# A change to a kernel

A Trainium2 kernel in raw Bass. Each change is traced through the code before it is run; then its result is given, and at the end why.

## The kernel

This version passes the check below. Parts that the changes do not touch are left out, as marked.

~~~python
from contextlib import ExitStack
import concourse.bass as bass
from concourse import mybir
F32 = mybir.dt.float32
F32R = mybir.dt.float32r
I32 = mybir.dt.int32
ALU = mybir.AluOpType
ACT = mybir.ActivationFunctionType
AX = mybir.AxisListType
P = 128
NB, C, D = 64, 64, 1024
KC = D // P
NW = 16
E0, R0 = 8, 16
E1, R1 = 16, 64
# ... lines 16 to 18 left out
GB = 4
GR = GB * C
GT = GR // P
NG = NB // GB
XRING = 6
NS = NG // 2
GS = 2 * GT
PAIRS_MAX = (NB + NW) // 2
SLOTS = 2 * PAIRS_MAX + 16
# ... lines 28 to 31 left out
TOK = NB * C
NX = 2 * TOK // P + E1
FIRST = 8
# ... lines 35 to 39 left out
DRING = 4
FRING = 4
HRING = 8
# ... lines 43 to 49 left out
T_ALONE = T_PLAN + NW + 1
T_BATCH = T_ALONE + SLOTS // 2
T_END = T_BATCH + NB
# ... lines 53 to 60 left out
    def __init__(self, engine, sem, value=0):
        self.engine, self.sem, self.value = engine, sem, value
# ... lines 63 to 70 left out
def build(nc, xT, id0, id1, w0, p0T, rb0, b0T, w1T, baseT, q1T, bias1, out):
# ... lines 72 to 77 left out
    with ctx:
        def sem(name):
            return ctx.enter_context(nc.semaphore(name))
# ... lines 81 to 92 left out
        experts = w[:, :, :, :].rearrange("p a k d -> p (a k d)")
        ident = sb(ctx, "ident", [P, P])
        before = sb(ctx, "before", [P, P], F32R)
# ... lines 96 to 110 left out
        etab = sb(ctx, "etab", [1, NX], I32)
        with ExitStack() as s:
# ... lines 113 to 115 left out
            w0tab = sb(s, "w0tab", [P, NW * C])
            w0blk = [sb(s, f"w0blk{i}", [P, GT, P]) for i in range(2)]
            zsb = sb(s, "zsb", [P, GT, Z0])
            hw0 = sb(s, "hw0", [P, GS, E0 * R0])
# ... lines 120 to 128 left out
        with ExitStack() as s:
            held = [sb(s, f"held{i}", [P, D]) for i in range(HELD)]
            dl = [sb(s, f"dl{i}", [P, D]) for i in range(DRING)]
# ... lines 132 to 145 left out
        with ExitStack() as s:
            b0_hi = sb(s, "b0_hi", [P, D], F32R)
            b0_lo = sb(s, "b0_lo", [P, D], F32R)
            h0_hi = sb(s, "h0_hi", [P, 2 * GR], F32R)
            h0_lo = sb(s, "h0_lo", [P, 2 * GR], F32R)
# ... lines 151 to 157 left out
        with ExitStack() as s:
            lg = sb(s, "lg", [P, NT, E1])
            rt = sb(s, "rt", [P, 6, NT, E1])
            hot = sb(s, "hot", [P, NT, E1], F32R)
            hot_sum = sb(s, "hot_sum", [P, E1], F32R)
            etab_f = sb(s, "etab_f", [1, NX])
            rv = sb(s, "rv", [P, 9, NT])
            ev = sb(s, "ev", [P, 5, E1])
        with ExitStack() as s:
            hwn = [sb(s, f"hwn{i}", [P, Z2]) for i in range(HRING)]
            hwh = sb(s, "hwh", [P, 2, 2, P], F32R)
            hwl = sb(s, "hwl", [P, 2, 2, P], F32R)
        def kept_home(t):
            return held[t - FAR] if FAR <= t < FAR + HELD else nat[t % 2]
        psum = ctx.enter_context(nc.psum_tensor("psum", [P, 8 * 512], F32))
        def bank(i, n=1):
            return psum[:, i * 512:(i + n) * 512]
        z_ps = bank(0)[:, 0:GT * Z0].rearrange("p (m z) -> p m z", m=GT)
# ... lines 176 to 183 stand in the diff
        rbias_in = sem("rbias_in")
        b0_in = sem("b0_in")
        xg_first = [sem(f"xg_first{i}") for i in range(2)]
        id1_in = sem("id1_in")
        w0_in = sem("w0_in")
# ... lines 189 to 192 left out
        iota_done = sem("iota_done")
        ident_done = sem("ident_done")
        index_chain = sem("index_chain")
        gate_chain = sem("gate_chain")
# ... lines 197 to 202 stand in the diff
        blk_zero = sem("blk_zero")
        blk_ready = sem("blk_ready")
        z_done = sem("z_done")
        z_copied = sem("z_copied")
# ... lines 207 to 211 left out
        h0_hi_done = sem("h0_hi_done")
        h0_lo_done = sem("h0_lo_done")
        o_done = sem("o_done")
# ... lines 215 to 256 left out
        hwn_in = [sem(f"hwn_in{i}") for i in range(HRING)]
        hwT_done = sem("hwT_done")
        hwh_done = sem("hwh_done")
        hwl_done = sem("hwl_done")
        x_done = sem("x_done")
        dl_dve = sem("dl_dve")
        dl_act = sem("dl_act")
        dl_out = [sem(f"dl_out{i}") for i in range(DRING)]
# ... lines 265 to 293 left out
        m_f = idx[0:NB, 352:352 + SLOTS]
        r_f = idx[0:NW, 448:448 + NW + 1]
        g_f = idx[0:NW, 480:480 + NW + 2]
        rows_f = idx[0:1, 512:512 + T_END]
# ... lines 298 to 323 left out
        fill_ps = bank(6)[0:1, 320:320 + SLOTS]
        home_ps = bank(6)[0:NB, 416:416 + NW + 2]
        batch_ps = bank(6)[0:1, 440:440 + NB]
        block = ctx.enter_context(nc.Block())
        def w_used(e):
            return e.value_load(table[0:1, T_USED:T_USED + 1], min_val=1, max_val=NW)
        def start_of(e, u):
            return e.value_load(table[0:1, bass.ds(T_START + u, 1)], min_val=0, max_val=PAIRS_MAX)
        def xp_of(j, total, ks, b=slice(0, 2)):
            return xp[:, bass.ds(slot_of(j, total), 1), b, ks, :].rearrange("p a b i c -> p (a b) i c")
        def alone(e, j):
            return e.value_load(table[0:1, bass.ds(T_ALONE + j, 1)], min_val=0, max_val=1)
        def slot_of(j, total):
            return (j + total) % 2
        def yps_of(j, total, h):
            return psum[:, bass.ds((slot_of(j, total) * 2 + 3 + h) * 512, 512)]
        def plan_of(e, u):
            w = e.value_load(table[0:1, bass.ds(T_PLAN + u, 1)], min_val=0, max_val=(1 << 14) - 1)
# ... lines 342 to 345 left out
        def _(sp):
            def load_x(g, slot):
                sp.dma_start(xg[slot][:, :, :], xT[bass.ds(g, 1), :, :, :].rearrange("g p i r -> p (g i) r")
                             ).then_inc(xg_in[slot], 16)
            for q in range(2):
# ... lines 351 to 356 stand in the diff
                load_x(g, g)
            sp.dma_start(q1raw[:, :, :], q1T).then_inc(const_in, 16)
            sp.dma_start(bias[:, :], bias1).then_inc(const_in, 16)
            for g in range(4, XRING):
                load_x(g, g)
            def store_x(g):
                sp.wait_ge(x1_added, 4 * g + 4)
                sp.dma_start(x1s[g * GB:(g + 1) * GB, :, :].rearrange("b p (i c) -> p b i c", c=C),
                             x1g[g % 2][:, :, :, :]).then_inc(x1_out[g % 2], 16)
            for g in range(NG):
                store_x(g)
                if g + XRING < NG:
                    load_x(g + XRING, g % XRING)
            for s in range(2):
                sp.wait_ge(x1_out[s], 16 + 16 * (NG // 2))
            sp.wait_ge(table_ready, 1)
            used = w_used(sp)
            total = start_of(sp, used)
            def load_pair(j):
                for h in range(2):
                    b = sp.value_load(table[0:1, bass.ds(T_LOAD + 2 * j + h, 1)], min_val=0, max_val=2 * NB + SLOTS - 1)
                    sp.dma_start(xp[:, bass.ds(slot_of(j, total), 1), h, :, :].rearrange("p a i c -> p (a i) c"),
                                 acts[bass.ds(b, 1), :, :].rearrange("b p (i c) -> p (b i) c", c=C)
                                 ).then_inc(xp_in, 16)
            def store_pair(j):
# ... lines 382 to 388 left out
                for h in range(2):
                    sp.dma_start(rhs[bass.ds(home[h], 1), :, :].rearrange("b c z -> (b c) z"),
                                 rhl[h * C:(h + 1) * C, :]).then_inc(rh_out, 16)
# ... lines 392 to 397 left out
            sp.dma_start(rawb[:, 1, :], baseT[0, :, HALF:D]).then_inc(rawb_in, 16)
# ... lines 399 to 441 left out
            for s in range(NX):
                sp.wait_ge(dl_dve, s + 1)
                sp.wait_ge(dl_act, s + 1)
                sp.dma_start(dls[s * P:(s + 1) * P, :], dl[s % DRING][:, :]).then_inc(dl_out[s % DRING], 16)
# ... lines 446 to 449 left out
            sp.wait_ge(x_done, 2 * NX)
# ... lines 451 to 499 left out
        def _(pool):
# ... lines 501 to 513 left out
            pool.memset(ident[:, :], 0.0).then_inc(ident_done, 1)
# ... lines 515 to 524 left out
            pool.wait_ge(w0_in, 16 * 3)
            def w0_block(g, slot):
                for m in range(GT):
                    for h in range(2):
                        a = pool.value_load(ids0[0:1, bass.ds(g * GB + m * 2 + h, 1)], min_val=0, max_val=NW - 1)
                        last = pool.tensor_copy(w0blk[slot][h * C:(h + 1) * C, m, h * C:(h + 1) * C],
                                                w0tab[h * C:(h + 1) * C, bass.ds(a * C, C)])
                        last.then_inc(blk_ready, 1)
# ... lines 533 to 540 left out
            pool.wait_ge(table_ready, 1)
# ... lines 542 to 551 left out
            pool.wait_ge(const_split, 2)
            pool.wait_ge(x1_added, 4 * (2 * XRING))
            for h in range(2):
# ... lines 555 to 557 left out
                pool.dma_start(xp[:, bass.ds(slot_of(0, total), 1), h, :, :].rearrange("p a i c -> p (a i) c"),
                               x1s[bass.ds(b, 1), :, :].rearrange("b p (i c) -> p (b i) c", c=C)).then_inc(xp_first, 16)
            for s in range(2):
                pool.wait_ge(x1_out[s], 16 + 16 * (NG // 2))
# ... lines 562 to 568 left out
            for s in range(NX):
                if s >= HRING:
                    pool.wait_ge(hwT_done, (s - HRING) // 2 + 1)
                pool.indirect_dma_start(
                    hwn[s % HRING][:, :], None, rhs[0:NB, :, :].rearrange("b c z -> (b c) z"),
                    bass.IndirectOffsetOnAxis(ap=rows[:, s:s + 1], axis=0)).then_inc(hwn_in[s % HRING], 16)
            for a in range(DRING):
                pool.wait_ge(dl_out[a], 16 * ((NX + DRING - 1 - a) // DRING))
            for f in range(NT):
# ... lines 578 to 580 left out
                for k, g in enumerate((ga, gb)):
                    pool.indirect_dma_start(
                        g[f % FRING][:, :], None, dls[:, :],
                        bass.IndirectOffsetOnAxis(ap=slots[:, k * NT + t:k * NT + t + 1], axis=0)
                    ).then_inc(g_in[f % FRING], 16)
        @block.scalar
        def _(act):
            act.dma_start(id_i, id1.rearrange("(b a) -> b a", a=1)).then_inc(id1_in, 16)
# ... lines 589 to 597 stand in the diff
            def z_copy(g):
                act.wait_ge(z_done, g + 1)
                act.activation(zsb[:, :, :], z_ps, ACT.Copy).then_inc(z_copied, 1)
            def two_groups(n):
# ... lines 602 to 622 stand in the diff
                    act.wait_ge(xp_first, 32)
                else:
                    act.wait_ge(xp_in, 32 * j)
                act.activation(xp_hi[:, ks, :].rearrange("p i (b c) -> p b i c", b=2), xp_of(j, total, ks),
                               ACT.Copy).then_inc(xp_hi_done, 1)
            def y_copy(j, alone):
                act.wait_ge(yT_done, 2 * j + 2)
                if alone:
                    for h in range(2):
                        last = act.activation(yp[0:C, h * 512:(h + 1) * 512], yps_of(j, total, h)[C:P, :], ACT.Copy)
                    last.then_inc(yp_act, 1)
                else:
                    act.activation(yp[:, 0:512], yps_of(j, total, 0), ACT.Copy).then_inc(yp_act, 1)
            def y_turned(v):
                for half in range(2):
                    ks = slice(half * KC // 2, (half + 1) * KC // 2)
# ... lines 639 to 641 left out
                    act.activation(yq_hi[:, ks, :], bank(half).rearrange("p (i r) -> p i r", r=P), ACT.Copy
# ... lines 643 to 650 left out
            def base_high(j):
                with act.If(j < PARTS):
# ... lines 653 to 656 left out
                    act.activation(part, home, ACT.Copy).then_inc(base_hi_done, 1)
            def rh_part(v):
                act.wait_ge(rh_done, v + 2)
                act.wait_ge(rhl_ready, 2 * v + 1)
                act.activation(rht[:, :], rh_ps[:, Z1:2 * Z1], ACT.Copy).then_inc(rht_ready, 1)
            def step(j, lone, u_next=None):
                def w_chunks(chunks):
                    if u_next is not None:
                        for i in chunks:
                            act.wait_ge(mm_done, KC * j + i + 1)
                            act.wait_ge(raw_in[i], 16 * u_next + 16)
                            act.activation(w_hi[:, i, :], raw[:, i, :], ACT.Copy).then_inc(w_hi_done, 1)
# ... lines 669 to 683 left out
            act.wait_ge(table_ready, 1)
            act.wait_ge(const_split, 2)
# ... lines 686 to 689 left out
            for s in range(2):
                act.wait_ge(x1_out[s], 16 + 16 * (NG // 2))
# ... lines 692 to 699 left out
            def y_high(t, q):
# ... lines 701 to 706 left out
                ks = slice(2 * q, 2 * q + 2)
                act.activation(xp_hi[:, ks, :].rearrange("p i (b c) -> p b i c", b=2), xp[:, t % 2, :, ks, :], ACT.Copy
                               ).then_inc(yh_done, 1)
            def keep(t):
# ... lines 711 to 714 left out
                for h in range(2):
                    act.activation(home[:, h * 512:(h + 1) * 512], bank(3 + 2 * (t % 2) + h), ACT.Copy
                                   ).then_inc(kept_done, 1)
            def expert_high(i):
                act.wait_ge(raw_in[i], used * 16 + 16)
                for h in range(2):
                    ps, e = slice(h * R1, (h + 1) * R1), 2 * i + h
                    act.activation(experts[ps, e * D:(e + 1) * D], raw[ps, i, :], ACT.Copy).then_inc(exp_hi_done, 1)
            def hw_high(m):
# ... lines 724 to 730 stand in the diff
            expert_high(1)
            for q in range(4):
                y_high(1, q)
                expert_high(2 + q)
            act.wait_ge(yT_out, total * 32 + 64)
            keep(0)
            expert_high(6)
# ... lines 738 to 743 stand in the diff
                    act.wait_ge(shift1, 1)
# ... lines 745 to 756 stand in the diff
                    if n % 4 == 3:
                        y_high(t + 1, n // 4)
                    if n == 15:
                        keep(t)
            def x1_biased(f):
                act.wait_ge(x1t_in[f % FRING], 32 * (f // FRING) + 32)
                x = x1t[f % FRING]
                for i in range(KC):
                    last = act.activation(x[:, :, i, :], x[:, :, i, :], ACT.Identity, bias=bias[:, i:i + 1])
                last.then_inc(x1b_done, 1)
# ... lines 767 to 777 left out
        def _(dve):
# ... lines 779 to 798 left out
            def index_2():
# ... lines 800 to 815 left out
                link(ts(pos_f, pos_f, 2.0, -1.0, ALU.mult, ALU.add))
# ... lines 817 to 821 left out
                link(ts(part16_f, part_f[0:NW, :], float(NW), None, ALU.subtract))
                ts(g_f, iota_f[0:NW, 0:NW + 2], pos_f, None, ALU.is_gt).then_inc(idx_dve, 1)
            def index_3():
# ... lines 825 to 829 left out
                link(tt(home_f, home_f, q_f, ALU.add))
# ... lines 831 to 833 left out
                link(dve.scalar_tensor_tensor(out=slot_f, in0=first_f, scalar=2.0, in1=q_f,
                                              op0=ALU.mult, op1=ALU.add))
                link(ts(later_f, q_f, 0.0, None, ALU.is_gt))
# ... lines 837 to 845 stand in the diff
                    link(dve.scalar_tensor_tensor(out=plan, in0=more, scalar=64.0, in1=value,
                                                  op0=ALU.mult, op1=ALU.add))
                link(ts(last_f, iota_f[0:1, 1:NW + 2], rows_f[:, T_USED:T_PLAN], 8192.0, ALU.is_equal, ALU.mult))
# ... lines 849 to 859 stand in the diff
                link(ts(slot_iota, slot_iota, float(NB), None, ALU.add))
                link(tt(slot_iota, slot_iota, m_f[0:1, :], ALU.mult))
                link(tt(rows_f[:, T_LOAD:T_STORE], rows_f[:, T_LOAD:T_STORE], slot_iota, ALU.add))
                dve.tensor_copy(table[0:1, :], rows_f).then_inc(table_ready, 1)
            def second_layer_constants():
                link(ts(desc1[:, :], iota_f[:, 0:E1], -1.0, float(E1), ALU.mult, ALU.add))
                link(dve.tensor_copy(iota[:, :], iota_i))
                link(ts(tok[:, :], iota_f[:, 0:NT], float(P), part_f, ALU.mult, ALU.add))
                link(ts(tok[:, :], tok[:, :], 1.0, None, ALU.add))
# ... lines 869 to 871 left out
                tt(q2[:, :, Z1:2 * Z1], q1raw[:, :, :], q2[:, :, 0:Z1].bitcast(F32), ALU.subtract
                   ).then_inc(const_split, 1)
            def gates(link, n, desc, shift_sem, exp_sem, turn, eps):
# ... lines 875 to 878 left out
                tt(sh, lg, bcast(mx, 2, n), ALU.subtract).then_inc(shift_sem, 1)
# ... lines 880 to 889 left out
                link(tt(oh2, oh1, oh2, ALU.add))
# ... lines 891 to 893 left out
                if eps:
                    link(dve.reduce_sum(zz, e, AX.X))
                    link(dve.scalar_tensor_tensor(out=s, in0=zz, scalar=eps, in1=s, op0=ALU.mult, op1=ALU.add))
# ... lines 897 to 900 left out
            def gates0(n):
                ln = Chain(dve, gate_chain, n * CH0)
                dve.wait_ge(yz_done, 2 * n + 2)
                for k in range(2):
                    ln(tt(sm[:, 2, k * GT:(k + 1) * GT, 0:E0], yz_ps[k][:, :, 0:E0], bcast(rbias[:, :], 1, GT), ALU.add))
                w = gates(ln, E0, desc0, shift0, exp0, n + 1, None)
                assert ln.value == (n + 1) * CH0
                for m in range(GS):
# ... lines 909 to 917 stand in the diff
                    dve.wait_ge(x1_out[g % 2], (g - g % 2) * 8 + 16)
                for q in (2 * part, 2 * part + 1):
                    dve.wait_ge(o_done, 4 * g + q + 1)
                    ks = slice(2 * q, 2 * q + 2)
                    tt(x1g[g % 2][:, :, ks, :].rearrange("p b i c -> p i b c"),
                       bank(3 + q).rearrange("p (i b c) -> p i b c", i=2, b=GB),
                       x[:, ks, :].rearrange("p i (b c) -> p i b c", b=GB), ALU.add).then_inc(x1_added, 1)
            def w_low(n, i):
                dve.wait_ge(w_hi_done, n * KC + i + 1)
                tt(w_lo[:, i, :], raw[:, i, :], w_hi[:, i, :].bitcast(F32), ALU.subtract).then_inc(w_lo_done, 1)
            index_0()
            for m in range(GS):
                link(ts(desc0[:, m, :], iota_f[:, 0:E0], -1.0, float(E0), ALU.mult, ALU.add))
# ... lines 931 to 956 stand in the diff
                with dve.If(one > 0):
                    dve.wait_ge(xp_hi_done, 2 * j + half + 1)
                    tt(xp_hi[:, ks, C:P], xp_of(j, total, ks, slice(0, 1)).rearrange("p b i c -> p (b i) c"),
                       xp_hi[:, ks, 0:C].bitcast(F32),
                       ALU.subtract).then_inc(xp_lo_done, 1)
                with dve.Else():
                    dve.wait_ge(xp_hi_done, 2 * j + half + 1)
                    tt(xp_lo[:, ks, :].rearrange("p i (b c) -> p b i c", b=2), xp_of(j, total, ks),
                       xp_hi[:, ks, :].bitcast(F32).rearrange("p i (b c) -> p b i c", b=2), ALU.subtract
                       ).then_inc(xp_lo_done, 1)
            def y_copy(j, alone):
                if alone:
                    dve.wait_ge(yp_act, j + 2)
                    for h in range(2):
                        hs = slice(h * 512, (h + 1) * 512)
                        last = tt(yp[0:C, hs], yps_of(j, total, h)[0:C, :], yp[0:C, hs], ALU.add)
                    last.then_inc(yp_dve, 1)
# ... lines 974 to 977 left out
            def y_turned(v, half):
                ks = slice(half * KC // 2, (half + 1) * KC // 2)
                dve.wait_ge(yq_hi_done, 2 * v + half + 1)
                tt(yq_lo[:, ks, :], bank(half).rearrange("p (i r) -> p i r", r=P), yq_hi[:, ks, :].bitcast(F32),
                   ALU.subtract).then_inc(yq_lo_done, 1)
            def base_low(j):
                with dve.If(j < PARTS):
# ... lines 985 to 989 left out
                    tt(low, home, high.bitcast(F32), ALU.subtract).then_inc(base_lo_done, 1)
            def rh_sum(v):
                dve.wait_ge(rht_ready, v + 1)
                dve.wait_ge(rh_out, 32 * v + 32)
                tt(rhl[:, 0:2 * R1].rearrange("p (a r) -> p a r", a=2), bcast(rh_ps[:, 0:R1], 1, 2),
                   bcast(rht[:, 0:R1], 1, 2), ALU.add).then_inc(rhl_ready, 1)
                tt(rhl[:, 2 * R1:Z2], rh_ps[:, R1:Z1], rht[:, R1:Z1], ALU.add).then_inc(rhl_ready, 1)
# ... lines 997 to 1016 left out
            dve.wait_ge(table_ready, 1)
# ... lines 1018 to 1022 left out
            for s in range(2):
                dve.wait_ge(x1_out[s], 16 + 16 * (NG // 2))
# ... lines 1025 to 1039 left out
            def expert_low(i):
                for h in range(2):
                    ps, other, e = slice(h * R1, (h + 1) * R1), slice((1 - h) * R1, (2 - h) * R1), 2 * i + h
                    dve.wait_ge(exp_hi_done, e + 1)
                    tt(experts[other, e * D:(e + 1) * D], raw[ps, i, :], experts[ps, e * D:(e + 1) * D].bitcast(F32),
                       ALU.subtract).then_inc(exp_lo_done, 1)
            rl = Chain(dve, route_chain)
# ... lines 1047 to 1051 left out
            def choose_first():
                dve.wait_ge(lg_in, 16)
                rl(dve.reduce_max(mx, lg[:, :, :], AX.X))
                tt(sh, lg[:, :, :], bcast(mx, 2, E1), ALU.subtract).then_inc(shift1, 1)
# ... lines 1056 to 1100 left out
            def tile_of_rows():
                rl(tt(hot_a[:, :, :], bcast(iota[:, 0:NX], 1, 2 * NT), bcast(place_f[:, 0, :], 2, NX), ALU.is_equal))
                for k in range(2):
                    ks = slice(k * NT, (k + 1) * NT)
                    tt(hot_a[:, ks, :], hot_a[:, ks, :].bitcast(F32), bcast(tok[:, :], 2, NX), ALU.mult
# ... lines 1106 to 1111 left out
            def slot_rows():
                spread = rt[:, 2, 0:NX // E1, :].rearrange("p t e -> p (t e)")
                dve.wait_ge(hot_b_used, 8)
                found = bank(7)[:, 0:NX]
                rl(ts(spread, found, 0.0, tok[:, 0:1], ALU.is_equal, ALU.mult))
                dve.scalar_tensor_tensor(out=rows[:, :], in0=found, scalar=-1.0, in1=spread, op0=ALU.add, op1=ALU.add
                                         ).then_inc(rows_done, 1)
            def expert_past(h):
                n = NX // 2
                past = rt[0:1, 0:2, :, :].rearrange("p a t e -> p (a t e)")[:, 0:n * E1].rearrange(
                    "p (s e) -> p s e", e=E1)
                if h == 0:
                    rl(tt(upto, off, tiles, ALU.add))
# ... lines 1125 to 1135 stand in the diff
            expert_low(1)
            for q in range(4):
                y_low(1, q)
                expert_low(2 + q)
# ... lines 1140 to 1162 left out
                if n in (3, 5):
                    expert_past((n - 3) // 2)
                if n % 2 == 1:
                    y_low(7, n // 2)
# ... lines 1167 to 1179 stand in the diff
                    if n % 4 == 3:
                        y_low(t + 1, n // 4)
            def add_experts(f):
                t = ORDER[f]
                a = f % FRING
                dve.wait_ge(g_in[a], 32 * (f // FRING) + 32)
                if t < KEPT:
# ... lines 1187 to 1194 left out
                    dve.scalar_tensor_tensor(out=fin[a][:, :], in0=ga[a][:, :], scalar=g1[:, t:t + 1], in1=base,
                                             op0=ALU.mult, op1=ALU.add).then_inc(n1_done, 1)
                    dve.wait_ge(n1_done, sum(i < KEPT for i in ORDER[:f + 1]))
                elif t == NT - 1:
                    dve.wait_ge(ft_done, 2 * (f - FRING) + 2)
                    for h in range(2):
# ... lines 1201 to 1206 left out
                        dve.scalar_tensor_tensor(out=fin[a][:, hs], in0=gb[a][:, hs], scalar=g2[:, t:t + 1],
                                                 in1=fin[a][:, hs], op0=ALU.mult, op1=ALU.add).then_inc(n2_done, 1)
# ... lines 1209 to 1219 left out
                dve.scalar_tensor_tensor(out=fin[a][:, :], in0=gb[a][:, :], scalar=g2[:, t:t + 1], in1=fin[a][:, :],
                                         op0=ALU.mult, op1=ALU.add).then_inc(n2_done, 1)
            def finish(f):
                dve.wait_ge(x1b_done, f + 1)
                for h in range(2):
# ... lines 1225 to 1227 left out
                    tt(x, turned(f, h).rearrange("p (i b c) -> p i b c", b=2, c=C), x, ALU.add).then_inc(out_ready, 1)
# ... lines 1229 to 1241 left out
        def _(pe):
            mm = pe.matmul
            def index_sums(n):
                pe.wait_ge(idx_dve, n)
                if n == 1:
                    last = mm(prefix_ps, before_f, hot_f, start=True, stop=True)
                elif n == 2:
                    mm(npb_ps, ones_f, hot_even_f, start=True, stop=True)
                    mm(npc_ps, hot_f, even_f, start=True, stop=True)
                    last = mm(nseq_ps, hot_f, ones_f[:, 0:1], start=True, stop=True)
                elif n == 3:
                    mm(pos_ps, hotT_f, pos_f, start=True, stop=True)
                    mm(start_ps, npw_f, g_f, start=True, stop=True)
                    mm(odd_ps, hotT_f, odd_f, start=True, stop=True)
                    last = mm(home_ps, nsw_f, g_f, start=True, stop=True)
                else:
                    mm(rows_ps[:, T_LOAD:T_STORE], part_f[0:NB, :], m_f, start=True, stop=True)
                    mm(rows_ps[:, T_STORE:T_ADAPTER], home_f, m_f, start=True, stop=True)
                    mm(rows_ps[:, T_ADAPTER:T_START], part16_f, r_f, start=True, stop=True)
                    mm(rows_ps[:, T_START:T_ODD], np_f, g_f, start=True, stop=True)
                    mm(rows_ps[:, T_ODD:T_USED], odd_f, r_f, start=True, stop=True)
                    mm(rows_ps[:, T_USED:T_PLAN], used_f, ones_f[0:NW, 0:1], start=True, stop=True)
                    mm(fill_ps, ones_f[:, 0:1], m_f, start=True, stop=True)
                    last = mm(batch_ps, part_f[0:NB, :], home_hot_f, start=True, stop=True)
                last.then_inc(idx_pe, 1)
# ... lines 1267 to 1270 left out
            def z_of(g, m):
                slot = g % XRING
                if m == 0:
                    pe.wait_ge(xg_in[slot], g // XRING * 16 + (16 if slot else 0))
                    pe.wait_ge(z_copied, g)
                for i in range(KC):
                    last = mm(z_ps[:, m, :], xg[slot][:, i, m * P:(m + 1) * P], p0[:, i, :],
                              start=i == 0, stop=i == KC - 1)
                if m == GT - 1:
                    last.then_inc(z_done, 1)
            def first_z(q):
                pe.wait_ge(p0_in[q], 16)
                pe.wait_ge(xg_first[q], 16)
                for i in range(q * KC // 2, (q + 1) * KC // 2):
                    for m in range(GT):
                        last = mm(z_ps[:, m, :], xg[0][:, i, m * P:(m + 1) * P], p0[:, i, :],
                                  start=i == 0 and m == 0, stop=i == KC - 1, skip_group_check=True)
                if q == 1:
                    last.then_inc(z_done, 1)
            def y_of(g):
                pe.wait_ge(z_copied, g + 1)
                pe.wait_ge(blk_ready, 4 * g + 4)
                if g >= 2:
                    pe.wait_ge(hw0_ready, GS * (g // 2))
                for m in range(GT):
# ... lines 1296 to 1333 stand in the diff
            first_z(1)
# ... lines 1335 to 1344 stand in the diff
            pe.wait_ge(table_ready, 1)
            def turn(v):
                pe.wait_ge(yp_act, v + 1)
# ... lines 1348 to 1350 left out
                for i in range(KC):
                    last = pe.transpose(psum[:, i * P:(i + 1) * P], yp[:, i * P:(i + 1) * P], ident[:, :])
                    if i % (KC // 2) == KC // 2 - 1:
                        last.then_inc(yT_done, 1)
            def rh_of(v):
                pe.wait_ge(yq_lo_done, 2 * v + 3)
                pe.wait_ge(rhl_ready, 2 * v + 1)
                for i in range(KC):
                    mm(rh_ps, yq_hi[:, i, :], q2[:, i, :], start=i == 0, stop=False, skip_group_check=True)
                    last = mm(rh_ps[:, 0:Z1], yq_lo[:, i, :], q2[:, i, 0:Z1], start=False, stop=i == KC - 1,
                              skip_group_check=True)
                last.then_inc(rh_done, 1)
            def y_of_pair(j, n_w, two):
                for i in range(KC):
# ... lines 1365 to 1367 left out
                    for h in range(2):
                        hs = slice(h * 512, (h + 1) * 512)
                        yps = yps_of(j, total, h)
                        if two:
                            last = split_product(yps, xp_hi[:, i, :], xp_lo[:, i, :],
                                                 w_hi[:, i, hs], w_lo[:, i, hs], i == 0, i == KC - 1)
                        else:
                            mm(yps, xp_hi[:, i, :], w_hi[:, i, hs], start=i == 0, stop=False,
                               skip_group_check=True)
                            last = mm(yps, xp_hi[:, i, :], w_lo[:, i, hs], start=False, stop=i == KC - 1,
                                      skip_group_check=True)
                    last.then_inc(mm_done, 1)
# ... lines 1380 to 1383 left out
            pe.wait_ge(const_split, 2)
# ... lines 1385 to 1394 left out
            def base_part(t, n):
# ... lines 1396 to 1406 left out
                hs = slice(h * 512, (h + 1) * 512)
                last = split_product(bank(3 + 2 * (t % 2) + h), xp_hi[:, k, :], xp_lo[:, k, :],
                                     base_hi[:, k, hs], base_lo[:, k, hs], k == 0, k == KC - 1)
                if n % 4 == 3:
                    last.then_inc(y_used, 1)
            def rank_sums():
                pe.wait_ge(hot_ready, 1)
                mm(bank(0), before[:, :], hot[:, :, :].rearrange("p t e -> p (t e)"), start=True, stop=False,
                   skip_group_check=True)
                for t in range(NT - 1):
                    mm(bank(0)[:, (t + 1) * E1:NT * E1].rearrange("p (t e) -> p t e", e=E1), ones[:, :],
                       bcast(hot[:, t, :], 1, NT - 1 - t), start=False, stop=t == NT - 2, skip_group_check=True)
                mm(bank(1)[:, 0:E1], ones[:, :], hot_sum[:, :], start=True, stop=True).then_inc(sums_done, 1)
            def row_sums(n):
# ... lines 1421 to 1423 left out
                for i in range(8):
                    kt = 8 * n + i
                    last = mm(bank(7)[:, 0:NX], hot_b[n % 2][:, i, :], hot_a[:, kt, :], start=kt == 0,
# ... lines 1427 to 1449 stand in the diff
                if f >= 2 and part.start == 0:
                    pe.wait_ge(out_ready, 2 * f - 2)
                for i in range(KC)[part]:
                    last = pe.transpose(turned(f, i // 4)[:, (i % 4) * P:(i % 4 + 1) * P],
                                        fin[f % FRING][:, i * P:(i + 1) * P], ident[:, :])
                    if i % 4 == 3:
                        last.then_inc(ft_done, 1)
            for t in range(FIRST):
                for n in range(16):
                    base_part(t, n)
                    if t == 0 and n == 1:
                        turn(total)
                    if t == 0 and n == 5:
# ... lines 1463 to 1478 stand in the diff
                    turn_hw(s // 2 + 1)
            f = 0
            for i in range(LAST):
                now = finishes(i)
                for n in range(16):
# ... lines 1484 to 1486 left out
                    if i == LAST - 1 and n == 14:
                        turn_out(NT - 1, slice(0, KC // 2))
                f += len(now)
            turn_out(f, slice(KC // 2, KC))
def kernel(**inputs):
# ... lines 1492 to 1496 left out
    experts_b = a["L1_ffn_B"].transpose(0, 2, 1).reshape(1, E1 * R1, D)
# ... lines 1498 to 1513 left out
    for name, array in arrays.items():
        array = np.ascontiguousarray(array)
        feeds[name] = array
        args.append(nc.dram_tensor(name, array.shape, mybir.dt.from_np(array.dtype), kind="ExternalInput").ap())
# ... lines 1518 to 1521 left out
~~~

## The check

Each version is built for the chip and then run in the instruction-level simulator with its race detector on. The run must end, and the outputs must be finite and agree with the reference within bounds. A version can fail by a data race, a semaphore race, a deadlock, NaN or inf, wrong values, a read of memory that it has not written, or a refusal by the build. The simulator fills memory that was never written with NaN and refuses most reads of bytes that still belong to an earlier tile. The race detector takes semaphore waits and drains, with what follows from them, as order. Queue order serves between TensorE's matmuls and transposes, except in the row-tile case below; on another engine it does not order a compute instruction's write after an earlier compute instruction's read, whatever the distance. It also counts as data races, when nothing orders them, two engines on one PSUM bank and 32-partition quadrant, reads included; two matmuls from different row tiles of one tiling mode into one bank and quadrant; and two Pool instructions in which different Q7 cores both read or both write the same 16 partitions, the cores being counted from each operand's start partition. A wait on an engine's compute instruction covers its earlier compute instructions. Most reads of SBUF or PSUM bytes last written under another tensor's name are refused, padding included.

## Change 1, to the kernel above

~~~diff
--- before.py
+++ after.py
@@ -176,8 +176,9 @@
         yz_ps = [bank(b)[:, 0:GT * Z0].rearrange("p (m z) -> p m z", m=GT) for b in (1, 7)]
         h0T_ps = bank(2)
         rh_ps = bank(2)[:, 0:2 * Z1]
-        def hwT_ps(m):
-            return bank(2 + m % 2 * 5)[:, 0:2 * P].rearrange("p (a r) -> p a r", a=2)
+        hwT_ps = bank(7)[:, 0:2 * P].rearrange("p (a r) -> p a r", a=2)
+        def delta_ps(s, h):
+            return bank((2 * s + h) % 3)
         def turned(f, h):
             return bank((0, 1, 2, 7)[f % 2 * 2 + h])
         const_in = sem("const_in")
@@ -197,6 +198,7 @@
         p0_in = [sem(f"p0_in{i}") for i in range(2)]
         idx_dve = sem("idx_dve")
         idx_pe = sem("idx_pe")
+        idx_read = sem("idx_read")
         table_ready = sem("table_ready")
         const_split_hi = sem("const_split_hi")
         const_split = sem("const_split")
@@ -351,6 +353,8 @@
                 ks = slice(q * KC // 2, (q + 1) * KC // 2)
                 sp.dma_start(p0[:, ks, :], p0T[:, ks, :]).then_inc(p0_in[q], 16)
                 sp.dma_start(xg[0][:, ks, :], xT[0, :, ks, :]).then_inc(xg_first[q], 16)
+            for h in range(2):
+                sp.dma_start(w0tab[h * C:(h + 1) * C, :], w0).then_inc(w0_in, 16)
             load_x(1, 1)
             sp.dma_start(b0raw[:, :], b0T).then_inc(b0_in, 16)
             for g in range(2, 4):
@@ -589,9 +593,6 @@
             act.dma_start(id_row_i, id1.partition_broadcast(NW)).then_inc(id1_in, 16)
             act.dma_start(ids0[0:1, :], id0.rearrange("(a b) -> a b", a=1)).then_inc(w0_in, 16)
             act.dma_start(rbias[:, :], rb0.partition_broadcast(P)).then_inc(rbias_in, 16)
-            act.wait_ge(xg_first[0], 16)
-            for h in range(2):
-                act.dma_start(w0tab[h * C:(h + 1) * C, :], w0).then_inc(w0_in, 16)
             def w_high(i, n_in):
                 act.wait_ge(raw_in[i], n_in)
                 act.activation(w_hi[:, i, :], raw[:, i, :], ACT.Copy).then_inc(w_hi_done, 1)
@@ -602,21 +603,27 @@
                 act.wait_ge(shift0, n + 1)
                 act.activation(sm[:, 1, :, :], sm[:, 0, :, :], ACT.Exp).then_inc(exp0, 1)
                 act.wait_ge(h0T_done, n + 1)
-                act.activation(h0_hi[:, :], h0T_ps, ACT.Copy).then_inc(h0_hi_done, 1)
-                if n < NS - 1:
-                    for k in range(2):
-                        z_copy(2 * n + 2 + k)
-                        if NS - 5 <= n:
-                            w_high(2 * (n - NS + 5) + k, 16)
+                for k in range(2):
+                    g = 2 * n + k
+                    if n > 0:
+                        act.wait_ge(o_done, 4 * (g - 2) + 4)
+                    rows_of_g = slice(k * GR, (k + 1) * GR)
+                    act.activation(h0_hi[:, rows_of_g], h0T_ps[:, rows_of_g], ACT.Copy).then_inc(h0_hi_done, 1)
             z_copy(0)
-            z_copy(1)
             act.wait_ge(b0_in, 16)
             act.activation(b0_hi[:, :], b0raw[:, :], ACT.Copy).then_inc(const_split_hi, 1)
+            z_copy(1)
+            z_copy(2)
             for n in range(NS):
                 two_groups(n)
                 if n == 0:
                     act.wait_ge(const_in, 16 * 2)
                     act.activation(q2[:, :, 0:Z1], q1raw[:, :, :], ACT.Copy).then_inc(const_split_hi, 1)
+                for k in range(2):
+                    if 2 * n + 3 + k < NG:
+                        z_copy(2 * n + 3 + k)
+                    if n < NS - 1 and NS - 5 <= n:
+                        w_high(2 * (n - NS + 5) + k, 16)
             def x_high(j, half):
                 ks = slice(half * KC // 2, (half + 1) * KC // 2)
                 if isinstance(j, int):
@@ -724,7 +731,7 @@
                 act.wait_ge(hwT_done, m + 1)
                 if m >= 2:
                     act.wait_ge(x_done, 4 * m - 4)
-                act.activation(hwh[:, m % 2, :, :], hwT_ps(m), ACT.Copy).then_inc(hwh_done, 1)
+                act.activation(hwh[:, m % 2, :, :], hwT_ps, ACT.Copy).then_inc(hwh_done, 1)
             act.wait_ge(mm_done, total * KC)
             expert_high(0)
             rh_part(total)
@@ -738,6 +745,8 @@
             expert_high(7)
             for t in range(2, FIRST + 1):
                 for q in range(4):
+                    if t == FIRST and q == 3:
+                        hw_high(0)
                     y_high(t, q)
                 keep(t - 1)
                 if t == 3:
@@ -745,12 +754,11 @@
                     act.activation(rt[:, 1, :, :], rt[:, 0, :, :], ACT.Exp).then_inc(exp1, 1)
                     act.wait_ge(shift2, 1)
                     act.activation(rv[:, 4, :], rv[:, 2, :], ACT.Exp).then_inc(exp1, 1)
-            hw_high(0)
             for s in range(NX):
                 act.wait_ge(x_done, 2 * s + 2)
                 if s >= DRING:
                     act.wait_ge(dl_out[s % DRING], 16 * (s // DRING))
-                act.activation(dl[s % DRING][:, 512:1024], bank(1), ACT.Copy).then_inc(dl_act, 1)
+                act.activation(dl[s % DRING][:, 512:1024], delta_ps(s, 1), ACT.Copy).then_inc(dl_act, 1)
                 if s % 2 == 0 and s + 2 < NX:
                     hw_high(s // 2 + 1)
                 for t, n in mixed(s):
@@ -837,9 +845,13 @@
                 link(tt(later_f, odd_ps, later_f, ALU.mult))
                 link(tt(slot_f, slot_f, later_f, ALU.add))
                 ts(m_f, iota_f[0:NB, 0:SLOTS], slot_f, None, ALU.is_equal).then_inc(idx_dve, 1)
-            def index_4():
+            def index_read():
                 dve.wait_ge(idx_pe, 4)
                 link(dve.tensor_copy(rows_f[:, 0:T_PLAN], rows_ps))
+                link(ts(m_f[0:1, :], fill_ps, -1.0, 1.0, ALU.mult, ALU.add))
+                dve.tensor_copy(rows_f[:, T_BATCH:T_END], batch_ps).then_inc(idx_read, 1)
+            def index_4():
+                dve.wait_ge(idx_read, 1)
                 plan = rows_f[:, T_PLAN:T_ALONE]
                 for more, value in ((rows_f[:, T_ODD:T_USED], rows_f[:, T_START + 1:T_ODD]),
                                     (plan, rows_f[:, T_START:T_ODD - 1])):
@@ -849,11 +861,9 @@
                 link(tt(plan, plan, last_f, ALU.add))
                 link(ts(rows_f[:, T_ADAPTER:T_START], rows_f[:, T_ADAPTER:T_START], float(NW), None, ALU.add))
                 link(ts(slot_iota, iota_f[0:1, 0:SLOTS], float(NB), None, ALU.add))
-                link(ts(m_f[0:1, :], fill_ps, -1.0, 1.0, ALU.mult, ALU.add))
                 link(tt(slot_iota, slot_iota, m_f[0:1, :], ALU.mult))
                 link(tt(rows_f[:, T_STORE:T_ADAPTER], rows_f[:, T_STORE:T_ADAPTER], slot_iota, ALU.add))
                 link(tt(rows_f[:, T_ALONE:T_BATCH], m_f[0:1, 1:SLOTS:2], m_f[0:1, 0:SLOTS:2], ALU.subtract))
-                link(dve.tensor_copy(rows_f[:, T_BATCH:T_END], batch_ps))
                 link(ts(total_f, rows_f[:, T_ODD - 1:T_ODD], 2.0, None, ALU.mult))
                 link(ts(slot_iota, iota_f[0:1, 0:SLOTS], total_f, None, ALU.subtract))
                 link(ts(m_f[0:1, :], slot_iota, 0.0, None, ALU.is_ge))
@@ -909,9 +919,11 @@
                     tt(hw0[:, m, :].rearrange("p (e r) -> p e r", e=E0),
                        yz_ps[m // GT][:, m % GT, E0:Z0].rearrange("p (e r) -> p e r", e=E0),
                        bcast(w[:, m, :], 2, R0), ALU.mult).then_inc(hw0_ready, 1)
-            def hidden_low(n):
-                dve.wait_ge(h0_hi_done, n + 1)
-                tt(h0_lo[:, :], h0T_ps, h0_hi[:, :].bitcast(F32), ALU.subtract).then_inc(h0_lo_done, 1)
+            def hidden_low(g):
+                rows_of_g = slice(g % 2 * GR, (g % 2 + 1) * GR)
+                dve.wait_ge(h0_hi_done, g + 1)
+                tt(h0_lo[:, rows_of_g], h0T_ps[:, rows_of_g], h0_hi[:, rows_of_g].bitcast(F32), ALU.subtract
+                   ).then_inc(h0_lo_done, 1)
             def add_x(g, part):
                 x = xg[g % XRING]
                 if part == 0:
@@ -931,26 +943,40 @@
             index_1()
             index_2()
             index_3()
-            index_4()
+            index_read()
             dve.wait_ge(rbias_in, 16)
             gates0(0)
             dve.wait_ge(const_split_hi, 1)
             tt(b0_lo[:, :], b0raw[:, :], b0_hi[:, :].bitcast(F32), ALU.subtract).then_inc(const_split, 1)
-            for n in range(NS):
-                hidden_low(n)
-                if n > 0:
+            for n in range(NS - 1):
+                hidden_low(2 * n)
+                hidden_low(2 * n + 1)
+                if n == 0:
+                    index_4()
+                else:
                     add_x(2 * n - 1, 1)
+                if n == NS - 2:
+                    gates0(n + 1)
                 add_x(2 * n, 0)
                 add_x(2 * n, 1)
                 if n == 1:
                     dve.wait_ge(const_split_hi, 2)
                     second_layer_constants()
-                for i in (2 * (n - NS + 5) - 1, 2 * (n - NS + 5)):
-                    if 0 <= i < KC:
-                        w_low(0, i)
-                if n < NS - 1:
+                if n < NS - 2:
                     gates0(n + 1)
-                add_x(2 * n + 1, 0)
+                    add_x(2 * n + 1, 0)
+                if NS - 5 <= n < NS - 2:
+                    w_low(0, 2 * (n - NS + 5))
+                    w_low(0, 2 * (n - NS + 5) + 1)
+            hidden_low(NG - 2)
+            add_x(NG - 3, 0)
+            add_x(NG - 3, 1)
+            hidden_low(NG - 1)
+            w_low(0, KC - 2)
+            add_x(NG - 2, 0)
+            add_x(NG - 2, 1)
+            w_low(0, KC - 1)
+            add_x(NG - 1, 0)
             add_x(NG - 1, 1)
             def x_low(j, half, one):
                 ks = slice(half * KC // 2, (half + 1) * KC // 2)
@@ -1125,11 +1151,11 @@
                 rl(tt(past, bcast(upto[0:1, :], 1, n), bcast(iota[0:1, h * n:(h + 1) * n], 2, E1), ALU.is_le))
                 rl(dve.reduce_sum(etab_f[:, h * n:(h + 1) * n], past, AX.X))
             def expert_table():
-                rl(ts(etab_f[:, :], etab_f[:, :], float(E1 - 1), None, ALU.min))
+                rl(ts(etab_f[:, :], etab_f[:, :], float(E1 - 1), float(D), ALU.min, ALU.mult))
                 dve.tensor_copy(etab[:, :], etab_f[:, :]).then_inc(etab_ready, 1)
             def hw_low(m):
                 dve.wait_ge(hwh_done, m + 1)
-                tt(hwl[:, m % 2, :, :], hwT_ps(m), hwh[:, m % 2, :, :].bitcast(F32), ALU.subtract
+                tt(hwl[:, m % 2, :, :], hwT_ps, hwh[:, m % 2, :, :].bitcast(F32), ALU.subtract
                    ).then_inc(hwl_done, 1)
             expert_low(0)
             rh_sum(total)
@@ -1167,13 +1193,14 @@
             slot_rows()
             expert_table()
             for q in range(4):
+                if q == 3:
+                    hw_low(0)
                 y_low(8, q)
-            hw_low(0)
             for s in range(NX):
                 dve.wait_ge(x_done, 2 * s + 1)
                 if s >= DRING:
                     dve.wait_ge(dl_out[s % DRING], 16 * (s // DRING))
-                dve.tensor_copy(dl[s % DRING][:, 0:512], bank(0)).then_inc(dl_dve, 1)
+                dve.tensor_copy(dl[s % DRING][:, 0:512], delta_ps(s, 0)).then_inc(dl_dve, 1)
                 if s % 2 == 0 and s + 2 < NX:
                     hw_low(s // 2 + 1)
                 for t, n in mixed(s):
@@ -1296,38 +1323,41 @@
                     last = mm(yz_ps[g % 2][:, m, :], w0blk[g % 2][:, m, :], zsb[:, m, :], start=True, stop=True)
                 last.then_inc(yz_done, 1)
             def expand(g):
+                pe.wait_ge(h0_lo_done, g + 1)
                 for q in range(4):
                     if g > 0:
                         pe.wait_ge(x1_added, 4 * g + q - 3)
                     elif q == 3:
-                        pe.wait_ge(table_ready, 1)
+                        pe.wait_ge(idx_read, 1)
                     for i in (2 * q, 2 * q + 1):
                         o = bank(3 + q)[:, (i % 2) * GR:(i % 2 + 1) * GR]
                         hs = slice(g % 2 * GR, (g % 2 + 1) * GR)
                         last = split_product(o, b0_hi[:, i * P:(i + 1) * P], b0_lo[:, i * P:(i + 1) * P],
                                              h0_hi[:, hs], h0_lo[:, hs], i % 2 == 0, i % 2 == 1)
                     last.then_inc(o_done, 1)
-                    if q == 0 and g + 2 < NG:
-                        y_of(g + 2)
-            def two_groups(n):
+            def turn_h0(n):
                 pe.wait_ge(hw0_ready, GS * (n + 1))
                 if n > 0:
-                    pe.wait_ge(h0_lo_done, n)
+                    pe.wait_ge(h0_lo_done, 2 * n)
                 for m in range(GS):
                     last = pe.transpose(h0T_ps[:, m * P:(m + 1) * P], hw0[:, m, :], ident[:, :])
                 last.then_inc(h0T_done, 1)
+            def two_groups(n):
                 if n < NS - 1:
-                    z_of(2 * n + 2, 1)
-                if n == 0:
-                    pe.wait_ge(const_split, 1)
-                pe.wait_ge(h0_lo_done, n + 1)
+                    turn_h0(n)
+                    z_of(2 * n + 3, 0)
+                    y_of(2 * n + 2)
+                    z_of(2 * n + 3, 1)
+                    if n == 0:
+                        pe.wait_ge(const_split, 1)
+                    y_of(2 * n + 3)
                 expand(2 * n)
-                if n < NS - 1:
-                    z_of(2 * n + 3, 0)
-                    z_of(2 * n + 3, 1)
+                if n == NS - 2:
+                    turn_h0(n + 1)
                 expand(2 * n + 1)
                 if n < NS - 2:
                     z_of(2 * n + 4, 0)
+                    z_of(2 * n + 4, 1)
             index_sums(1)
             index_sums(2)
             first_z(0)
@@ -1335,10 +1365,11 @@
             index_sums(3)
             z_of(1, 0)
             y_of(0)
+            index_sums(4)
             z_of(1, 1)
-            index_sums(4)
             y_of(1)
             z_of(2, 0)
+            z_of(2, 1)
             pe.wait_ge(ident_done, 2)
             for n in range(NS):
                 two_groups(n)
@@ -1427,23 +1458,25 @@
                               stop=kt == 2 * NT - 1, skip_group_check=True)
                 last.then_inc(hot_b_used, 1)
             def turn_hw(m):
-                if m >= 2:
-                    pe.wait_ge(hwl_done, m - 1)
+                if m >= 1:
+                    pe.wait_ge(hwl_done, m)
                 for a in range(2):
                     s = 2 * m + a
                     pe.wait_ge(hwn_in[s % HRING], 16 * (s // HRING) + 16)
-                    last = pe.transpose(hwT_ps(m)[:, a, :], hwn[s % HRING][:, 0:2 * R1], ident[:, :])
+                    last = pe.transpose(hwT_ps[:, a, :], hwn[s % HRING][:, 0:2 * R1], ident[:, :])
                 last.then_inc(hwT_done, 1)
             def expert_of(s):
-                return pe.value_load(etab[0:1, s:s + 1], min_val=0, max_val=E1 - 1)
+                return nc.values_load(etab[0:1, s:s + 1], engines=[mybir.EngineType.PE], min_val=0,
+                                      max_val=(E1 - 1) * D,
+                                      skip_runtime_bounds_check_because="VectorE bounds every entry to 15 * D")
             def expert(s, e):
                 pe.wait_ge(hwl_done, s // 2 + 1)
                 for h in range(2):
-                    if s > 0:
-                        pe.wait_ge(dl_act if h else dl_dve, s)
-                    m = experts[:, bass.ds(e * D + h * 512, 512)]
-                    mm(bank(h), hwh[:, s // 2 % 2, s % 2, :], m, start=True, stop=False, skip_group_check=True)
-                    mm(bank(h), hwl[:, s // 2 % 2, s % 2, :], m, start=False, stop=True, skip_group_check=True
+                    if 2 * s + h >= 3:
+                        pe.wait_ge(dl_dve if h else dl_act, s - 1 + h)
+                    m = experts[:, bass.ds(e + h * 512, 512)]
+                    mm(delta_ps(s, h), hwh[:, s // 2 % 2, s % 2, :], m, start=True, stop=False, skip_group_check=True)
+                    mm(delta_ps(s, h), hwl[:, s // 2 % 2, s % 2, :], m, start=False, stop=True, skip_group_check=True
                        ).then_inc(x_done, 1)
             def turn_out(f, part=slice(0, KC)):
                 pe.wait_ge(n2_done, f + 1 + (part.start > 0))
@@ -1463,16 +1496,17 @@
                         rh_of(total)
                     if t == FIRST - 2 and n % 2 == 1:
                         row_sums(n // 2)
+                    if t == FIRST - 1 and n == 13:
+                        turn_hw(0)
                 if t == 2:
                     rank_sums()
             pe.wait_ge(etab_ready, 1)
             pe.wait_ge(exp_lo_done, E1)
-            turn_hw(0)
-            e = expert_of(0)
+            ahead = [expert_of(0), expert_of(1)]
             for s in range(NX):
-                expert(s, e)
-                if s + 1 < NX:
-                    e = expert_of(s + 1)
+                expert(s, ahead.pop(0))
+                if s + 2 < NX:
+                    ahead.append(expert_of(s + 2))
                 for t, n in mixed(s):
                     base_part(t, n)
                 if s % 2 == 0 and s + 2 < NX:
~~~

### Trace

1. Hunks, in order.
- `hwT_ps` becomes bank 7 only; `delta_ps(s, h)` is bank `(2s+h) % 3`.
- New semaphore `idx_read`.
- The two `w0tab` DMAs move from ACT to SP, still incrementing `w0_in`; ACT's `xg_first[0]` wait goes.
- ACT `two_groups` copies `h0T_ps` (bank 2) in two halves, each with an `h0_hi_done` increment; the `z_copy` and `w_high` order changes.
- `hw_high(0)` moves before `y_high(8, 3)`; the dl copies read `delta_ps`.
- `index_4` is split into `index_read` and `index_4`.
- `hidden_low` works per group; DVE's first-layer loop is reordered.
- `expert_table` multiplies by D; `hw_low(0)` moves.
- PE: `expand`, `turn_h0`, `two_groups` and the prologue are reordered.
- `turn_hw` waits `hwl_done` m; `expert_of` uses `values_load`; expert waits change; `turn_hw(0)` moves to t=7, n=13.

2. `w0tab`. Pool runs `pool.wait_ge(w0_in, 16 * 3)`. Contributions are `ids0` (16, ACT) and two halves (32, SP), so 48 means all three landed. The Trainium skill's DMA page warns that a partial count on a shared semaphore proves nothing; here the wait takes the full total. Closed.

3. Index split. `index_read` waits `idx_pe` 4, copies `rows_ps`, reads `fill_ps`, then copies `batch_ps` with `idx_read` +1. The first two are linked, and the increment of the last covers earlier DVE instructions. `expand(0)` at q=3 overwrites bank 6 after `pe.wait_ge(idx_read, 1)`, so the bank 6 reads are over. `index_4` waits `idx_read` before using `rows_f` and `m_f`. It runs at n=0 and `second_layer_constants` at n=1, so the `link` order stays linear. The exact bank of `rows_ps` is in left-out lines; the removed q=3 wait stood at the same place. Closed on printed lines.

4. Can `zsb`, a single buffer, be overwritten before `y_of` reads it? `z_copy(g+1)` waits `z_done` g+2, incremented by `z_of(g+1, 1)`. Prologue: `y_of(0)` precedes `z_of(1,1)`, `y_of(1)` precedes `z_of(2,1)`. Trip n=3: `z_of(9,0)`, `y_of(8)`, `z_of(9,1)`, `y_of(9)`, then `z_of(10,*)` after the expands. Each `y_of(g)` precedes the increment for g+1, and the skill's TensorE page says matmuls complete in program order. Bank 0 is protected by `pe.wait_ge(z_copied, g)`. Closed.

5. Does the first-layer schedule deadlock?
- n=0: PE `turn_h0(0)` needs `hw0_ready` 4 from `gates0(0)`. `y_of(2)` needs `z_copied` 3, given by the ACT prologue. `y_of(3)` needs `z_copied` 4, given after ACT `two_groups(0)`, which needs only `h0T_done` 1.
- n=3: `expand(6)` needs `h0_lo_done` 7, and `x1_added` 21 to 24, which DVE reaches with `add_x(5,0)` and `add_x(5,1)` before `add_x(6,0)`.
- n=6: DVE runs `gates0(7)` before `add_x(12,*)`. `expand(12)` needs at most `x1_added` 48, reached by `add_x(11,1)`. `turn_h0(7)` needs `hw0_ready` 32 and `h0_lo_done` 14, both reachable. `expand(13)` needs 52, from `add_x(12,1)`.
- n=7: ACT needs `o_done` 52 and 56. `expand(14)` needs `h0_lo_done` 15 and `x1_added` up to 56, from `add_x(13,*)` after `hidden_low(14)`. `expand(15)` needs 16 and 60, from `hidden_low(15)` and `add_x(14,*)`.
No cycle.

6. Reuse of `h0_hi` and `h0_lo` halves. ACT, for group g≥2, waits `o_done` 4(g−2)+4, the end of `expand(g-2)`, which read both halves. DVE's write of `h0_lo` follows `h0_hi_done` g+1, which follows that wait. SBUF reuse is closed.

7. Now bank 2 itself. ACT: `act.activation(h0_hi[:, rows_of_g], h0T_ps[:, rows_of_g], ACT.Copy).then_inc(h0_hi_done, 1)` for k=0 and k=1. DVE: `dve.wait_ge(h0_hi_done, g + 1)` and then `tt(h0_lo[:, rows_of_g], h0T_ps[:, rows_of_g], ...)`.
At n=0:
- ACT k=0 reads bank 2 columns 0:256, and `h0_hi_done` becomes 1.
- ACT k=1 has no wait, because `if n > 0` is false. It reads bank 2 columns 256:512, and `h0_hi_done` becomes 2.
- DVE `hidden_low(0)` waits for 1 only, then reads bank 2 columns 0:256.
Is ACT's second read ordered against DVE's first one? DVE waits for the first copy alone, and ACT waits for nothing DVE signals after that read. `h0T_ps = bank(2)` is one 512-column bank, and both operands span all 128 partitions, so all four quadrants coincide. Disjoint columns do not help: the skill's PSUM page says two engines reading one bank and quadrant at once collide, reads against reads included. The check counts this as a data race.

8. Could another wait separate them? `hidden_low(0)` follows `gates0(0)` and the `b0_lo` subtraction. The latter's `const_split_hi` wait is met by an ACT copy before `two_groups(0)`. DVE may therefore arrive before or after ACT's second copy, with no edge either way. The old code had one full copy and one increment before DVE's read. At n=3, k=1 waits `o_done` 24, from `expand(5)`. That expand does not depend on `hidden_low(6)`, so the same pair is open there too. The fault stands in every such pair of groups.

9. Delta banks. With q=2s+h, bank q%3 was last used by q−3. For h=0 that is (s−2, 1), read by ACT, needing `dl_act` s−1; the code waits `s - 1 + 0`. For h=1 it is (s−1, 0), read by DVE, needing `dl_dve` s; the code waits `s`. The first reuse is s=1, h=1, bank 0, `dl_dve` 1. Last, s=79 uses banks 2 and 0, and `turn_out` depends on `n2_done`, behind gathers that follow all `dl_out` waits. Bank 2's earlier `rh_ps` reads precede DVE's later `expert_low`, covered by `exp_lo_done` 16. Closed.

10. Bank 7. `turn_hw(0)` waits `hwn_in`; whether that follows `rows_done` lies in Pool's left-out lines, though the gathers read `rows`, written by `slot_rows` in its last read of bank 7. Later `turn_hw(m)` waits `hwl_done` m, after both readers of m−1. `hw_high(0)` needs PE at t=7, n=13, while `y_high(8,3)` replaces chunks last used at n=15; placing it first makes no cycle.

11. `etab` now holds e·1024, at most 15360. `bass.ds(e + h * 512, 512)` ends at 16384, exactly the width of `experts`. Two offsets held ahead are popped in order for s and s+1. Closed.

12. Weighing: waits, counts and buffer reuse otherwise close on the printed lines. The one fault is the unordered ACT and DVE reads of bank 2 in the split `h0T_ps` evacuation. It is met at n=0, is independent of data, and follows from missing order on every schedule. The forecast is a report of a PSUM bank conflict as a data race.

Verdict before the run: it fails with a data race (chance of passing: 5 in 100).

### Result

The version failed with a data race.

~~~text
PsumBankConflict: PSUM bank conflict (core 0): DVE READ(psum) and the earlier Activation READ(psum) both use PSUM bank 2, partitions 0-31, and nothing orders them: the earlier instruction is Activation instruction #11 and engine DVE is only synchronized with Activation instructions through #10.
Prior Instruction I-4588 : ACT Activation out=[dt.float32r@h0_hi_set+256:[[512, 128], [1, 256]]] in=[dt.float32@psum_set+1280:[[4096, 128], [1, 256]], 0, 1, 0] func=ActivationFunctionType.Copy  update:S[h0_hi_done]++1
Current Instruction I-6310 : DVE TensorTensor wait:S[h0_hi_done]>=1 out=[dt.float32r@h0_lo_set:[[512, 128], [1, 256]]] in=[dt.float32@psum_set+1024:[[4096, 128], [1, 256]], dt.float32@h0_hi_set:[[512, 128], [1, 256]]] op=AluOpType.subtract  update:S[h0_lo_done]++1
~~~

## Trying a fix

Step 7 found this fault: Activation instruction #11 is the k=1 copy of bank 2 (offset +1280), while DVE's read at +1024 waits for `h0_hi_done` 1, covering #10. Both copies of the pair must precede either `hidden_low` read; its wait serves all pairs.

~~~diff
--- before.py
+++ after.py
@@ -922,5 +922,5 @@
             def hidden_low(g):
                 rows_of_g = slice(g % 2 * GR, (g % 2 + 1) * GR)
-                dve.wait_ge(h0_hi_done, g + 1)
+                dve.wait_ge(h0_hi_done, g // 2 * 2 + 2)
                 tt(h0_lo[:, rows_of_g], h0T_ps[:, rows_of_g], h0_hi[:, rows_of_g].bitcast(F32), ALU.subtract
                    ).then_inc(h0_lo_done, 1)
~~~

Counts become 2, 2, 4, 4 up to 16, so both ACT reads precede both DVE reads. The new risk is a cycle: `hidden_low(2 * n)` now needs `expand(2 * n - 1)`. That expand needs `x1_added` 8n-4 and `h0_lo_done` 2n, both already given; for the tail these are 52 and 14. `turn_h0` stays behind the DVE reads. A fault hidden behind the first, in the left-out lines or the second layer, is the remaining risk. Chance of passing: 85 in 100.

The patched version passed the check.

The pass confirms that both ACT copies before either DVE read removes the race, and that no cycle follows in the simulator; the patched version was not run on a chip. It cures the fault. "Both copies of the pair must precede either `hidden_low` read" is too strong: making ACT's k=1 copy wait for `h0_lo_done` 2n+1 would also give order. "`hidden_low(2 * n)` now needs `expand(2 * n - 1)`" describes a new need only at n=7: for n=1 to 6, `turn_h0(n)` already came after that expand on TensorE, and `h0_hi_done` depends on `h0T_done`. Given up: `hidden_low(14)` running beside `expand(13)`. No hunk was tested alone.

## Why change 1 failed

The rule comes from the check: two engines on one PSUM bank and quadrant need order, reads included. Before the change, one copy of all of `h0T_ps` and its one increment stood ahead of DVE's only read.

A chip can be harmed too: the Trainium skill's PSUM page measured ScalarE and VectorE reads of one bank and quadrant raising `PSUM_COLLISION` and mostly returning wrong data.

The trace in hindsight. Step 7 decided it. Step 8 rightly found no other edge.

Step 6 is false in "which read both halves": `hs = slice(g % 2 * GR, (g % 2 + 1) * GR)` makes `expand(g-2)` read one column half of each tensor, the one that group g reuses. Its conclusion stands. Step 5 is false in "which needs only `h0T_done` 1": ACT's `two_groups(0)` also waits `shift0` 1, and the `const_in` wait stands between it and `z_copy(3)`. DVE signals `shift0` inside `gates0(0)`, before `hw0_ready` 4, so no cycle follows.

Step 3 leans on the left-out `rows_ps`, step 10 on Pool's left-out waits, and step 11's width on the left-out shape of `w`. The patched version does not touch those lines, so its pass supports them for the simulator only. The open pair at n=3 follows from the printed waits, though the message names only the first.

To carry over. When one PSUM evacuation is split into pieces with separate increments, check that a second engine's read is ordered against every piece in that bank and quadrant, for instance by waiting for the last one, or that the pieces lie in different banks or different quadrants. Disjoint columns give no protection, even between two reads.
